# A change to a kernel

A Trainium2 kernel in raw Bass for eight cores. Each change is traced through the code before it is run; then its result is given, and at the end why.

## The inputs

The reference program's inputs, by name, type and shape, before any split over the cores:

~~~text
x: float32 [32, 128, 128]
ctx_1024: float32 [32, 120, 128]
itok_BxS2_0_2047: int32 [32, 120]
mask_SxS2_ik1: int32 [128, 120]
mask_1x1xSxS2_ik0: int32 [1, 1, 128, 120]
L0_xattn_Wq: float32 [128, 128]
L0_xattn_bq: float32 [128]
L0_xattn_Wk: float32 [128, 128]
L0_xattn_bk: float32 [128]
L0_xattn_Wv: float32 [128, 128]
L0_xattn_bv: float32 [128]
L0_xattn_Wp: float32 [128, 128]
L0_xattn_bp: float32 [128]
L0_ffn_fast_b: float32 [16, 16]
L0_ffn_w_fc: float32 [512, 128]
L0_ffn_w_proj: float32 [128, 512]
L0_ffn_u: float32 [512, 16]
L0_ffn_v: float32 [16, 128]
L0_ffn_gate: float32 []
L1_xattn_Wq: float32 [128, 128]
L1_xattn_Wk: float32 [128, 128]
L1_xattn_Wv: float32 [128, 128]
L1_ffn_Wg: float32 [128, 8]
L1_ffn_gamma: float32 [8, 128]
L1_ffn_beta: float32 [8, 128]
L1_ffn_W1: float32 [8, 128, 512]
L1_ffn_b1: float32 [8, 512]
L1_ffn_W2: float32 [8, 512, 128]
L1_ffn_b2: float32 [8, 128]
L2_xattn_Wq: float32 [8, 8]
L2_xattn_Wk: float32 [8, 8]
L2_xattn_Wv: float32 [8, 8]
L2_xattn_Wo: float32 [128, 128]
L2_xattn_bo: float32 [128]
L2_ffn_norm_g: float32 [128]
L2_ffn_norm_b: float32 [128]
L2_ffn_slot_g: float32 [128]
L2_ffn_slot_b: float32 [128]
L2_ffn_scale: float32 [1]
L2_ffn_slot_embeds: float32 [16, 64, 128]
L2_ffn_Wg: float32 [16, 128, 256]
L2_ffn_bg: float32 [16, 256]
L2_ffn_Wu: float32 [16, 128, 256]
L2_ffn_bu: float32 [16, 256]
L2_ffn_Wd: float32 [16, 256, 128]
L2_ffn_bd: float32 [16, 128]
L3_xattn_Wq: float32 [128, 128]
L3_xattn_bq: float32 [128]
L3_xattn_Wk: float32 [128, 128]
L3_xattn_bk: float32 [128]
L3_xattn_Wv: float32 [128, 128]
L3_xattn_bv: float32 [128]
L3_xattn_Wo: float32 [128, 128]
L3_xattn_bo: float32 [128]
L3_ffn_scale: float32 [128]
L3_ffn_centroids: float32 [8, 128]
L3_ffn_up_w: float32 [8, 128, 512]
L3_ffn_down_w: float32 [8, 256, 128]
~~~

## The kernel

This version passes the check below. Parts that the changes do not touch are left out, as marked.

~~~python
from contextlib import ExitStack
import numpy as np
import concourse.bass as bass
from concourse import mybir
F32 = mybir.dt.float32
BF16 = mybir.dt.bfloat16
F16 = mybir.dt.float16
I32 = mybir.dt.int32
ALU = mybir.AluOpType
ACT = mybir.ActivationFunctionType
AX = mybir.AxisListType
NCORES = 8
NBATCH, N, D = 32, 128, 128
S2 = 120
NB = NBATCH // NCORES
T = NB * N
H, HD = 16, 8
E1, F1 = 8, 512
E2, SL2, F2 = 16, 64, 256
NS = E2 * SL2
# ... lines 21 to 24 left out
WS = 16.0
# ... lines 26 to 39 left out
KEEP, N_KEEP = columns(rank=E1, selh=H, sel=E1, v1=D, wg1=E1, gamma=E1, beta=E1, b2=E1, b1=4 * E1, norm_g=1,
                       norm_b=1, slot_g=1, slot_b=1, scale3=1, bd=E2, cent=E3, bgu=4 * E2, bq3=1, bk3=1)
# ... lines 42 to 49 left out
per("a1", mv=9, rs=3, xn=3 * NB, xn_ps=3, xnt=3, xb=1, kv_ps=2, k=2, vv=1, kexp=1, kn=3, q_ps=1, q=3, exp=1, qk=3,
    kvs_ps=2, qt_ps=1, kvm=1, qt=1, num_ps=2, o=3, ot_ps=1, ot=1, proj_ps=1, x=2, h_ps=4, relu=4, sq=4, dn_ps=1,
    v1_ps=1, v1_sb=1, t_ps=1, t_sb=1, s_ps=1, nm=2, p=1, pt_ps=1, pt=1, pv_ps=1, done=1)
per("at", mv=3, rs=1, xn=NB, xn_ps=2, xnt=2, xb=1, q_ps=2, qh=2, ql=2, qx_ps=2 * NK, qe=NK // 2 + NK, qf=NK // 2, s1_ps=NB * NJ, mx=NB * (NJ + 1),
    mxt_ps=NB, nh=NB, nm=NB, s2_ps=UNITS, exp=2 * UNITS, etl=UNITS - LAST, etd=LAST, pv_ps=UNITS, on=2 * NB, ot_ps=3, ot=3, proj_ps=3, done=3)
per("mn", mv=4, rs=2, xh=NB, xh_ps=1)
per("my", xn=NB)
per("m1", xx=1, xn_ps=1, xht=2, xlo=1, sc_ps=1, top=22, e2=1, cw_ps=1, cwt=1, cb_ps=E1, cbc=E1, ring=4 * E1,
# ... lines 58 to 64 stand in the diff
CHUNK, PIECE = 2048, 512
SPLIT = 3 * E2 * F2 + 2 * E3 * F3 + E3 * F3
PIECES = SPLIT // PIECE
PREP = dict(
    pool=("ones", "k2l", "va2", "va2", "betas", "wpj", "slot_rs", "slot_xn", "w1g", "va3", "va3", "w1g"),
# ... lines 70 to 73 left out
    tensor=("tiny_ps", "a1w_ps", "sums_ps", "low_ps", "bda_ps", "o2_ps", "betar_ps", "k3_ps", "ke2_ps", "ke2_ps", "beta_ps", "ke2_ps", "ke2_ps",
            "ke3_ps", "ke3_ps", "ke3_ps", "ke3_ps", "v3_ps", "set_ps", "set_ps"))
def pieces(e, c):
    counts = {(i, j): 2 if j == 2 else 1 for i in range(1, E1 + 1) for j in range(4) if (i, j) > (1, 0)}
    first = sum(n for step, n in counts.items() if step < (e, c))
# ... lines 79 to 87 stand in the diff
    def v(name, k):
        return PER[name] * RUN.get(stage, {}).get(name[:2], 0) + k
    return v
def build(nc, t, out):
    ctx = ExitStack()
    with ctx:
# ... lines 94 to 97 left out
        sem = semaphores("", PER)
# ... lines 99 to 109 left out
        WG = sb("WG", [D, E2, F2])
        WU = sb("WU", [D, E2, F2])
        WD = sb("WD", [128, E2, F2 // 128, D])
# ... lines 113 to 116 left out
        SET = sb("SET", [D, NS])
# ... lines 118 to 143 left out
        BUS = sb("BUS", [128, 2 * E2])
# ... lines 145 to 148 left out
        SGB = sb("SGB", [D, 2])
# ... lines 150 to 154 left out
        ONB = sb("ONB", [2, 128], BF16)
# ... lines 156 to 158 left out
        X = sb("X", [128, NB, D])
# ... lines 160 to 162 left out
        VA = dict(a2=sb("VA2", [S2, NB, H, 2 * (HD + 1)], F16), a3=sb("VA3", [S2, NB, H, 2 * (HD + 1)], F16))
# ... lines 164 to 192 left out
        R1 = aa(0, 1024, 2, T)
        R2 = aa(1024, 2048, 4, T)
# ... lines 195 to 202 left out
        MHT = sb("MHT", [128, NB, D])
        CWT = sb("CWT", [2 * E1, T], F16)
        MF = sb("MF", [128, 2, NB])
        SMALL = sb("SMALL", [128, 13, NB, E1])
# ... lines 207 to 210 left out
        CBC = ma(0, 2048, 4, T)
        HID = ma(4480, 2048, 4, T)
        YT = aa(0, 512)
        ACC = ma(6656, 512, NB, N)
        SLS = ma(0, 4096).bitcast(F16).rearrange("p (e a n) -> p e a n", e=E2, a=2)
        SLT = [m.rearrange("p (a n) -> p a n", a=2) for m in (ANT[:, :, :].rearrange("p b n -> p (b n)"), ma(6176, 512))]
        ES = ma(0, 8 * NB * (D + 1), 8, NB, D + 1)
# ... lines 218 to 224 stand in the diff
        MXS = ma(6688, 512, NB, N)
        NMT = ma(6688, 256).bitcast(BF16)
        NMB = ED[4]
        CTT = aa(0, 4096, 8, NB * N).rearrange("p k (b n) -> p k b n", b=NB)
        HLF = SMALL[:, 0:1].rearrange("p a b e -> p (a b e)")[:, 0:2 * NB].rearrange("p (b a) -> p b a", b=NB)
        MX4 = SM4[:, 0, :]
        MXH = SM4[:, 1, :].bitcast(BF16)[:, 0:NB]
# ... lines 232 to 255 left out
        def piece(p):
# ... lines 257 to 263 left out
            dst = whole[:, n * p:n * p + n, :]
# ... lines 265 to 276 left out
        ABS = SET[:, :].rearrange("p (a f) -> p a f", a=2)
        HALF = aa(3584, 1024, 2, F0)
        SCL = [m[:, :, :].rearrange("p b n -> p (b n)") for m in (MH, MHT)]
# ... lines 280 to 289 left out
        PS = ctx.enter_context(nc.psum_tensor("PS", [128, 8, 512], F32))
        def bank(k, lo=0, hi=512, rows=128):
            return PS[0:rows, k, lo:hi]
        def half4(k):
            return PS[:, k, 0:2 * N].rearrange("p (b n) -> p b n", b=2)
# ... lines 295 to 301 stand in the diff
        def _(pool):
            def rstd(v, fam, j=0):
                if fam == "mn":
                    pool.wait_ge(sem["mn_mv"], v("mn_mv", 3))
# ... lines 306 to 310 left out
            pool.memset(ONB[:, :], 1.0)
# ... lines 312 to 320 left out
            pool.tensor_tensor(X[:, :, :], X[:, :, :], BC[:, BP0, :].unsqueeze(1).to_broadcast([128, NB, D]),
                               ALU.add).then_inc(sem["a1_xb"], 1)
            def split(stage, src):
                high, low = (VA[stage][:, :, :, at:at + HD].rearrange("p b h d -> p (b h) d") for at in (0, HD + 1))
# ... lines 325 to 328 left out
                pool.tensor_tensor(low, src, high, ALU.subtract).then_inc(by(made), 1)
            pool.wait_ge(loaded["ct"], 16)
            pool.wait_ge(*ready("k2h"))
            pool.tensor_tensor(KHL["a2"][:, 1, :], CT[:, :, :].rearrange("p b n -> p (b n)"), KHL["a2"][:, 0, :],
                               ALU.subtract).then_inc(by("k2l"), 1)
# ... lines 334 to 336 left out
            def step(ins):
                own[0] += 1
                ins.then_inc(chain["pool"], 1)
                pool.wait_ge(chain["pool"], own[0])
# ... lines 341 to 347 left out
            w, half, scale = mid("pj"), HALF[:, 1, :], SCL[1]
# ... lines 349 to 352 left out
            pool.tensor_tensor(WPJ[:, :, :].rearrange("p c d -> p (c d)"), half, scale, ALU.mult).then_inc(by("wpj"), 1)
# ... lines 354 to 370 left out
            def attention(stage, bias):
# ... lines 372 to 374 left out
                pool.tensor_tensor(X[:, :, :], X[:, :, :], BC[:, bias, :].unsqueeze(1).to_broadcast([128, NB, D]),
                                   ALU.add).then_inc(sem["at_xb"], 1)
                for u in range(UNITS - LAST):
# ... lines 378 to 380 left out
                    pool.tensor_tensor(ETL[u % 3][0:S2], ET[u % 2][0:S2], ETH[u % 3][0:S2], ALU.subtract).then_inc(sem["at_etl"], 1)
            def m1():
# ... lines 383 to 386 left out
                for s in range(M1N):
                    if s == 3:
                        pool.wait_ge(sem["my_xn"], v("my_xn", NB))
                        pool.tensor_tensor(X[:, :, :], X[:, :, :], AN[:, :, :], ALU.add).then_inc(sem["m1_xx"], 1)
            def m2():
                v = turn("m2")
                rstd(v, "mn")
                for s in range(M2N):
# ... lines 395 to 401 left out
                    if j == 0 and 0 <= k < 8:
                        pool.wait_ge(sem["m2_high"], v("m2_high", k + 1))
                        dst = SLS[:, 2 * k:2 * k + 2, :, :]
                        pool.tensor_tensor(dst[:, :, 1, :], SLT[k % 2], dst[:, :, 0, :], ALU.subtract).then_inc(sem["m2_low"], 1)
                    e, j = divmod(s - M2E, 3)
                    n = 2 * e + j - 1
                    if j < 2 and 0 <= n < 2 * E2:
                        pool.wait_ge(sem["m2_high"], v("m2_high", 8 + n + 1))
                        dst = HTS[n // 2 % 2][:, n % 2, :, :]
                        pool.tensor_tensor(dst[:, 1, :], HT[n // 2 % 2][:, n % 2, :], dst[:, 0, :], ALU.subtract).then_inc(sem["m2_low"], 1)
            def m3():
                v = turn("m3")
                rstd(v, "mn")
                for s in range(M3N):
                    if s == 3:
                        pool.wait_ge(sem["my_xn"], v("my_xn", NB))
                        pool.tensor_tensor(X[:, :, :], X[:, :, :], AN[:, :, :], ALU.add).then_inc(sem["m3_xx"], 1)
                    n, j = divmod(s - 11, 2)
                    n -= 1
                    if j == 0 and 0 <= n < 2 * E3:
                        pool.wait_ge(sem["m3_high"], v("m3_high", n + 1))
                        pool.tensor_tensor(HMS[n % 4][:, 1, :], HM[n % 2], HMS[n % 4][:, 0, :], ALU.subtract).then_inc(sem["m3_low"], 1)
# ... lines 424 to 429 left out
        def _(act):
            def copy(dst, src, name):
                act.activation(dst, src, ACT.Copy).then_inc(sem[name], 1)
# ... lines 433 to 439 left out
            act.activation(kq, kq, ACT.Exp).then_inc(sem["a1_kexp"], 1)
# ... lines 441 to 449 left out
            act.activation(QK[:, 0, :, :], QK[:, 0, :, :], ACT.Exp).then_inc(sem["a1_exp"], 1)
# ... lines 451 to 454 left out
            act.activation(HALF[:, 1, :], SCL[1], ACT.Copy, scale=0.5).then_inc(by("half"), 1)
# ... lines 456 to 488 left out
            act.activation(AQT[:, :, :], bank4(1), ACT.Copy, scale=float(D) ** -0.5).then_inc(sem["a1_t_sb"], 1)
# ... lines 490 to 499 left out
            for k in range(2):
                act.wait_ge(*ready("set_ps", k + 1))
                act.activation(SET[:, 512 * k:512 * k + 512], bank(5 + k), ACT.Identity, bias=SGB[:, 1:2],
                               scale=SGB[:, 0:1]).then_inc(by("set"), 1)
            def attention(stage):
                v = turn(stage)
                def after(name, k=1):
                    act.wait_ge(sem["at_" + name], v("at_" + name, k))
# ... lines 508 to 532 left out
                for u in range(UNITS):
# ... lines 534 to 537 left out
                    act.activation(ET[u % 2][0:S2].rearrange("p (a h) n -> p a (h n)", a=2), src, ACT.Exp,
                                   scale=float(HD) ** -0.5).then_inc(sem["at_exp"], 1)
# ... lines 540 to 543 left out
                    act.activation(ETH[u % 3][0:S2].rearrange("p (a h) n -> p a (h n)", a=2), src, ACT.Exp,
                                   scale=float(HD) ** -0.5).then_inc(sem["at_exp"], 1)
# ... lines 546 to 551 left out
            def m1():
                v = turn("m1")
                for s in range(M1N):
# ... lines 555 to 559 left out
                    if s >= 11:
# ... lines 561 to 572 left out
                        for p in pieces(e, c):
# ... lines 574 to 576 left out
                            act.activation(high_half, src, ACT.Copy, scale=WS).then_inc(by("wh"), 1)
                        if (e, c) == (1, 0):
                            act.wait_ge(sem["m1_top"], v("m1_top", 14))
                            act.activation(SM4[:, 3, :], SM4[:, 2, :], ACT.Exp).then_inc(sem["m1_e2"], 1)
                        if (e, c) == (2, 0):
                            act.wait_ge(sem["m1_cw_ps"], v("m1_cw_ps", 1))
                            copy(CWT[:, :], bank(3, 0, T, 2 * E1), "m1_cwt")
# ... lines 584 to 589 left out
            def m2():
                v = turn("m2")
                def after(name, k=1):
                    act.wait_ge(sem["m2_" + name], v("m2_" + name, k))
                for s in range(M2N):
                    if s == 0:
                        act.wait_ge(sem["mn_xh_ps"], v("mn_xh_ps", 1))
                        act.activation(MHT[:, :, :], bank4(0), ACT.Identity, bias=vec("norm_b"),
                                       scale=vec("norm_g")).then_inc(sem["m2_xpt"], 1)
                    e, j = divmod(s - M2E, 3)
                    n = 2 * e + j - 1
                    if j < 2 and 0 <= n < 2 * E2:
                        after("ht", n + 1)
                        if n >= 4:
                            after("dn_ps", n // 2 - 1)
                        act.activation(HTS[n // 2 % 2][:, n % 2, 0, :], HT[n // 2 % 2][:, n % 2, :], ACT.Copy).then_inc(sem["m2_high"], 1)
                    if 0 <= e < E2 and j < 2:
# ... lines 607 to 613 stand in the diff
                        after("dn_ps", f + 1)
                        if f >= 4:
                            after("es_ps", f // 2 - 1)
                        act.activation(EO[f // 2 % 2][:, :, SL2 * (f % 2):SL2 * (f % 2) + SL2],
                                       bank(6, 0, 256).rearrange("p (b s) -> p b s", b=NB), ACT.Identity, scale=WS ** -2,
                                       bias=vec("bd", f)).then_inc(sem["m2_eo"], 1)
                    if j == 1 and e % 2 == 0 and 4 <= e <= E2 + 2:
# ... lines 621 to 623 left out
                        copy(ES[:, k, :, 0:D], bank4(7), "m2_es")
                    k, j = divmod(s - 2, 2)
                    if j == 0 and 0 <= k < 8:
                        after("mx", k + 1)
                        if k >= 5:
                            after("pd_ps", k - 4)
                        for b in range(NB):
                            last = act.activation(ED[k % 5][:, b, :], bank(LOGITS[k % 4], 128 * b, 128 * b + 128), ACT.Exp,
                                                  bias=NM2[:, k, b:b + 1], accum_out=ZZ2[:, k, b:b + 1])
                        last.then_inc(sem["m2_ex"], 1)
                    k, j = divmod(s - 7, 2)
                    if j == 0 and 0 <= k < 8:
                        after("pd_ps", k + 1)
                        if k >= 2:
                            after("sl_ps", k - 1)
                        copy(PD[k % 2][:, :, :], bank4(TURNED), "m2_pd")
                    k, j = divmod(s - 11, 2)
# ... lines 641 to 660 stand in the diff
                for s in range(M3N):
                    if s == 4:
                        act.wait_ge(sem["mn_xh_ps"], v("mn_xh_ps", 1))
                        act.activation(MHT[:, :, :], bank4(1), ACT.Copy, scale=vec("scale3")).then_inc(sem["m3_xpt"], 1)
                        act.activation(SQT[:, :, :], bank4(1), ACT.Square, scale=vec("scale3")).then_inc(sem["m3_xpt"], 1)
                        act.activation(MHS[:, 0, :], bank(1), ACT.Copy, scale=vec("scale3")).then_inc(sem["m3_xpt"], 1)
                    if s == 8:
                        act.wait_ge(sem["m3_oh_ps"], v("m3_oh_ps", 1))
                        copy(OHT[0:E3, :], bank(3, 0, T, E3), "m3_oht")
                    e, j = divmod(s - 11, 4)
                    if 0 <= e < E3 and j % 2 == 0:
# ... lines 672 to 675 left out
                        act.activation(SG[n % 2], bank(UPS[2 * n % 5]), ACT.Tanh, scale=0.5 / WS).then_inc(sem["m3_silu"], 1)
                    n, j = divmod(s - 11, 2)
# ... lines 678 to 683 left out
                    if s == M3N - 3:
                        act.wait_ge(sem["m3_dn_ps"], v("m3_dn_ps", 2 * E3))
                        act.activation(YT3[:, :, :], bank4(4), ACT.Copy, scale=0.5 * WS ** -2).then_inc(sem["m3_yt"], 1)
# ... lines 687 to 692 left out
        def _(dve):
            own = [0]
            def step(ins):
                own[0] += 1
                ins.then_inc(chain["vector"], 1)
                dve.wait_ge(chain["vector"], own[0])
            def stats(v, fam, j, x, eps=None, begun=False):
# ... lines 700 to 709 left out
                if fam == "mn":
                    dve.tensor_scalar(MF[:, 0, :], AMV[:, :, 1], 1.0 + eps, eps * LN_EPS, ALU.mult,
                                      ALU.add).then_inc(sem["mn_mv"], 1)
                dve.tensor_scalar(AVE[:, :], AMV[:, :, 1], LN_EPS, None, ALU.add).then_inc(sem[f"{fam}_mv"], 1)
# ... lines 714 to 718 left out
            def low(k):
                dve.wait_ge(*ready("w1h", k + 1))
                half = slice(E1 // 2 * k, E1 // 2 * k + E1 // 2)
                dve.tensor_tensor(W1S[:, half, F1:2 * F1], W1G, W1S[:, half, 0:F1], ALU.subtract).then_inc(by("w1l"), 1)
            def a1():
                v = turn("a1")
                x = X
                def after(name, k=1):
                    dve.wait_ge(sem["a1_" + name], k)
# ... lines 728 to 735 left out
                dve.tensor_tensor(kq, bank4(3, 128, S2), BC[0:S2, BK0, :].unsqueeze(1).to_broadcast([S2, NB, D]),
                                  ALU.add).then_inc(sem["a1_k"], 1)
                after("k", 1)
                step(dve.tensor_reduce(high, heads, AX.X, ALU.max))
                dve.tensor_tensor(heads, heads, high.unsqueeze(2).to_broadcast([S2, 64, HD]), ALU.subtract).then_inc(sem["a1_k"], 1)
                after("kv_ps", 2)
                dve.wait_ge(*ready("ones"))
                dve.tensor_tensor(VV[0:S2, :, 0:D], bank4(0, 128, S2), BC[0:S2, BV0, :].unsqueeze(1).to_broadcast([S2, NB, D]),
                                  ALU.add).then_inc(sem["a1_vv"], 1)
# ... lines 745 to 747 left out
                dve.tensor_tensor(q, bank4(2), BC[:, BQ0, :].unsqueeze(1).to_broadcast([128, NB, D]), ALU.add).then_inc(sem["a1_q"], 1)
                after("q", 1)
                dve.tensor_reduce(QKM[:, 0:64], qheads, AX.X, ALU.max).then_inc(sem["a1_q"], 1)
                after("q", 2)
                dve.tensor_tensor(qheads, qheads, QKM[:, 0:64].unsqueeze(2).to_broadcast([128, 64, HD]),
                                  ALU.subtract).then_inc(sem["a1_q"], 1)
                after("kexp")
                dve.tensor_reduce(total, heads, AX.X, ALU.add).then_inc(sem["a1_kn"], 1)
# ... lines 756 to 758 left out
                dve.tensor_reduce(QKS[:, 0:64], qheads, AX.X, ALU.add).then_inc(sem["a1_qk"], 1)
# ... lines 760 to 802 left out
                dve.tensor_tensor(OO[:, :, :], OO[:, :, :], QK[:, 0, :, :], ALU.add).then_inc(sem["a1_o"], 1)
# ... lines 804 to 808 left out
                dve.scalar_tensor_tensor(WFC[:, :], bank(7), GATE, ABS[:, 0, :], ALU.mult, ALU.add).then_inc(by("wfc"), 1)
# ... lines 810 to 813 left out
                dve.tensor_tensor(x[:, :, :], bank4(3), x[:, :, :], ALU.add).then_inc(sem["a1_x"], 1)
# ... lines 815 to 825 left out
                dve.tensor_scalar(SRS, SMV[:, :, 1], LN_EPS, None, ALU.add).then_inc(by("slot_mv"), 1)
# ... lines 827 to 841 left out
                dve.scalar_tensor_tensor(KHL["a3"][:, 1, :], bank(7, 0, NB * S2), vec("bk3"), KHL["a3"][:, 0, :], ALU.add,
                                         ALU.subtract).then_inc(by("k3l"), 1)
# ... lines 844 to 848 left out
                dve.tensor_tensor(x[:, :, :], bank4(1), x[:, :, :], ALU.add).then_inc(sem["a1_x"], 1)
# ... lines 850 to 856 left out
                dve.tensor_tensor(SS[:, :, :], bank4(3, S2), MB1[:, :].unsqueeze(1).to_broadcast([128, NB, S2]),
                                  ALU.add).then_inc(sem["a1_nm"], 1)
                after("nm", 1)
                dve.tensor_reduce(NM1[:, :], SS[:, :, :], AX.X, ALU.max, negate=True).then_inc(sem["a1_nm"], 1)
                low(0)
                dve.wait_ge(*ready("v3_ps"))
                dve.tensor_tensor(V32[0:S2], bank4(4, D, S2), BC[0:S2, BV3, :].unsqueeze(1).to_broadcast([S2, NB, D]),
                                  ALU.add).then_inc(by("v3"), 1)
# ... lines 865 to 871 left out
            def attention(stage, prev):
                v = turn(stage)
                x = X
                def after(name, k=1):
                    dve.wait_ge(sem["at_" + name], v("at_" + name, k))
# ... lines 877 to 879 left out
                for h in range(2):
                    after("qh", h + 1)
                    at = slice(2 * N * h, 2 * N * h + 2 * N)
                    if stage == "a2":
                        dve.tensor_tensor(QHL[:, 1, at], bank((1, 7)[h], 0, 2 * N), QHL[:, 0, at], ALU.subtract).then_inc(sem["at_ql"], 1)
                    else:
                        dve.scalar_tensor_tensor(QHL[:, 1, at], bank((1, 7)[h], 0, 2 * N), vec("bq3"), QHL[:, 0, at], ALU.add,
                                                 ALU.subtract).then_inc(sem["at_ql"], 1)
# ... lines 888 to 897 left out
                def highest(b, r):
                    for i in (2 * r, 2 * r + 1):
                        j, n = ORDER[i], NJ * b + i
                        after("s1_ps", n + 1)
                        dve.tensor_reduce(MX[:, b, NK * j:NK * j + NK], bank(n % 2 + (6 if (b, r) == (0, 1) else 0), 0, NK * S2).rearrange("p (h k) -> p h k", h=NK),
                                          AX.X, ALU.max, negate=True).then_inc(sem["at_mx"], 1)
                highest(0, 0)
                for b in range(NB):
# ... lines 906 to 912 left out
                    dve.scalar_tensor_tensor(NMX[:, b, :], HI[:, b % 2, :], NEGL[:, :], bank(6, 0, N), ALU.mult,
                                             ALU.add).then_inc(sem["at_nm"], 1)
# ... lines 915 to 918 left out
                for u in range(UNITS - LAST, UNITS):
                    after("exp", 2 * u + 2)
                    after("pv_ps", u - 2)
                    dve.tensor_tensor(ETL[u % 3][0:S2], ET[u % 2][0:S2], ETH[u % 3][0:S2], ALU.subtract).then_inc(sem["at_etd"], 1)
# ... lines 923 to 926 left out
                dve.tensor_tensor(x[:, 0:2, :], half4(1), x[:, 0:2, :], ALU.add).then_inc(sem["at_done"], 1)
# ... lines 928 to 931 left out
                for b, k in ((2, 3), (3, 0)):
                    after("proj_ps", b)
                    dve.tensor_tensor(x[:, b, :], bank(k, 0, N), x[:, b, :], ALU.add).then_inc(sem["at_done"], 1)
# ... lines 935 to 949 left out
            def m1():
                v = turn("m1")
                x = X
                def after(name, k=1):
                    dve.wait_ge(sem["m1_" + name], v("m1_" + name, k))
# ... lines 955 to 957 left out
                for s in range(M1N):
                    head(s, v, x, 1e-6, "a1_done")
                    if s == 4:
                        after("xht", 1)
                        flat = MHT[:, :, :].rearrange("p b n -> p (b n)").bitcast(F16)
                        dve.tensor_tensor(flat[:, T:2 * T], bank(1), flat[:, 0:T], ALU.subtract).then_inc(sem["m1_xlo"], 1)
# ... lines 964 to 982 left out
                    if s == 8:
# ... lines 984 to 992 left out
                        dve.tensor_tensor(CWF[:, :, E1:2 * E1], SMALL[:, 12], CWH, ALU.subtract).then_inc(sem["m1_top"], 1)
                    if s == 9:
                        low(1)
                    for p in pieces(*divmod(s - 11, 4)):
                        dve.wait_ge(*ready("wh", p + 1))
                        src, high_half, low_half = piece(p)
                        dve.scalar_tensor_tensor(low_half, src, WS, high_half, ALU.mult, ALU.subtract).then_inc(by("wl"), 1)
                    if s >= 11 + 7 and (s - 11) % 4 == 3:
# ... lines 1001 to 1005 left out
                        dst = ACC[:, :, :].rearrange("p b n -> p (b n)") if e == 0 else YT[:, :]
                        dve.scalar_tensor_tensor(dst, bank((4, 0)[e % 2]), vec("b2", e), CBC[:, e % 4, :],
                                                 ALU.add, ALU.mult).then_inc(sem["m1_t"], 1)
                        if e:
                            after("t", e + 1)
                            dve.tensor_tensor(ACC[:, :, :].rearrange("p b n -> p (b n)"), ACC[:, :, :].rearrange("p b n -> p (b n)"),
                                              YT[:, :], ALU.add).then_inc(sem["m1_acc"], 1)
                    if s == M1N - 1:
                        after("y_ps")
                        after("xx")
                        dve.tensor_tensor(x[:, :, :], bank4(5), x[:, :, :], ALU.add).then_inc(sem["m1_done"], 1)
            def m2():
                v = turn("m2")
                x = X
                def after(name, k=1):
                    dve.wait_ge(sem["m2_" + name], v("m2_" + name, k))
                for s in (0, 2):
                    head(s, v, x, LN_EPS, None, alone=False)
                for s in range(M2N):
# ... lines 1025 to 1033 stand in the diff
                        after("lt_ps", k + 1)
# ... lines 1035 to 1043 stand in the diff
                        dve.reciprocal(RZ2[:, k, :], ZZ2[:, k, :]).then_inc(sem["m2_rz"], 1)
                    k, j = divmod(s - 9, 2)
                    if j == 0 and 0 <= k < 8:
                        after("sl_ps", k + 1)
                        if k >= 2:
                            after("low", k - 1)
# ... lines 1050 to 1068 stand in the diff
                step(last)
                for b in range(NB):
                    at = (D + 1) * (b % 2)
                    last = dve.scalar_tensor_tensor(x[:, b, :], bank(2 + b // 2, at, at + D), NR2[:, b:b + 1],
                                                    x[:, b, :], ALU.mult, ALU.add)
                last.then_inc(sem["m2_done"], 1)
            def m3():
                v = turn("m3")
                x = X
                def after(name, k=1):
                    dve.wait_ge(sem["m3_" + name], v("m3_" + name, k))
# ... lines 1080 to 1082 left out
                for s in range(M3N):
                    head(s, v, x, 1e-6, None)
                    if s == 6:
                        after("ds_ps")
                        link(dve.tensor_tensor(SMALL[:, 0], bank(2, 0, NB * E3).rearrange("p (b e) -> p b e", b=NB),
                                               CSB[:, :].unsqueeze(1).to_broadcast([128, NB, E3]), ALU.add), 1)
                        link(dve.tensor_reduce(SM4[:, 0, :], SMALL[:, 0], AX.X, ALU.min), 2)
# ... lines 1090 to 1093 left out
                        link(dve.tensor_reduce(SM4[:, 1, :], SMALL[:, 2], AX.X, ALU.max), 5)
# ... lines 1095 to 1097 left out
                        dve.tensor_tensor(MHS[:, 1, :], MHT[:, :, :].rearrange("p b n -> p (b n)"), MHS[:, 0, :],
                                          ALU.subtract).then_inc(sem["m3_top"], 1)
                    for e in range(E3):
                        if s == max(10, 11 + 4 * e - 4):
# ... lines 1102 to 1105 left out
                            dve.tensor_tensor(XM[e % 2], MHS, bank(e % 2).unsqueeze(1).to_broadcast([128, 2, T]), ALU.mult).then_inc(sem["m3_xm"], 1)
                    e, j = divmod(s - 11, 4)
                    if 0 <= e < E3 and j % 2 == 0:
# ... lines 1109 to 1115 left out
                        dve.scalar_tensor_tensor(HM[n % 2], bank(UPS[(2 * n + 1) % 5]), 1.0 / WS, SG[n % 2], ALU.mult, ALU.mult).then_inc(sem["m3_hm"], 1)
                    if s == M3N - 1:
                        after("y_ps")
                        after("xx")
                        dve.tensor_tensor(x[:, :, :], bank4(5), x[:, :, :], ALU.add).then_inc(sem["m3_out"], 1)
# ... lines 1121 to 1127 left out
        def _(pe):
# ... lines 1129 to 1142 left out
            def warm(k, n):
                for _ in range(n):
                    mm(bank(k), SELX[:, SEL_QH, 0, :], SELX[:, SEL_QH, :, :], start=True, stop=True)
            def thrice(dst, w, cols, at, src, start, stop):
                mm(dst, w[:, at:at + 128], src[:, 0, :], start=start, stop=False)
                mm(dst, w[:, at:at + 128], src[:, 1, :], start=False, stop=False)
                return mm(dst, w[:, cols + at:cols + at + 128], src[:, 0, :], start=False, stop=stop)
            def a1():
                def after(name, k=1):
                    pe.wait_ge(sem["a1_" + name], k)
# ... lines 1153 to 1166 left out
                def keys(stage, k):
                    dst = bank(KEY_BANKS[stage][k], 0, NB * S2)
                    mm(dst, SELX[:, SEL_KH, k, :], KHL[stage][:, 0, :], start=True, stop=False)
                    mm(dst, SELX[:, SEL_KL, k, :], KHL[stage][:, 1, :], start=False, stop=True).then_inc(by(f"ke{stage[1]}_ps"), 1)
# ... lines 1171 to 1269 left out
                for k, done in enumerate((3, 4)):
                    pe.wait_ge(*ready("ke2", done))
# ... lines 1272 to 1277 left out
                for k, done in enumerate((1, 2)):
                    pe.wait_ge(*ready("ke3", done))
# ... lines 1280 to 1295 left out
                def after(name, k=1):
                    pe.wait_ge(sem["at_" + name], v("at_" + name, k))
# ... lines 1298 to 1432 left out
            def m1():
                v = turn("m1")
                def after(name, k=1):
                    pe.wait_ge(sem["m1_" + name], v("m1_" + name, k))
                for s in range(M1N):
# ... lines 1438 to 1458 left out
                    if s >= 11:
                        e, c = divmod(s - 11, 4)
                        if e < E1:
# ... lines 1462 to 1468 left out
                            high, low = (W1S[:, e, F1 * l + 128 * c:F1 * l + 128 * c + 128] for l in range(2))
                            mm(bank(5 + n % 3), high, flat[:, 0:T], start=True, stop=False)
                            mm(bank(5 + n % 3), high, flat[:, T:2 * T], start=False, stop=False)
                            mm(bank(5 + n % 3), low, flat[:, 0:T], start=False, stop=True).then_inc(sem["m1_up_ps"], 1)
# ... lines 1473 to 1492 left out
                        flip(5, ACC).then_inc(sem["m1_y_ps"], 1)
            def m2():
                v = turn("m2")
                def after(name, k=1):
# ... lines 1497 to 1503 stand in the diff
                    k, j = divmod(s, 2)
                    if j == 0 and k < 8:
                        if k >= 4:
                            after("ex", k - 3)
                            after("mx", k - 3)
                        mm(bank(LOGITS[k % 4]), SET[:, 128 * k:128 * k + 128], MHT[:, :, :], start=True,
                           stop=True).then_inc(sem["m2_lt_ps"], 1)
                    k, j = divmod(s - 7, 2)
                    if j == 0 and 0 <= k < 8:
                        after("ed", k + 1)
                        if k:
                            after("pd", k)
                        flip(TURNED, ED[k % 5]).then_inc(sem["m2_pd_ps"], 1)
                    k, j = divmod(s - 9, 2)
                    if j == 0 and 0 <= k < 8:
                        after("pd", k + 1)
                        if k >= 2:
                            after("sl", k - 1)
# ... lines 1522 to 1524 left out
                    e, j = divmod(s - M2E, 3)
                    if 2 <= e <= E2 + 1 and j == 0:
                        f = e - 2
                        after("low", 8 + 2 * f + 2)
                        if f:
                            after("eo", f)
                        for c in range(2):
                            last = thrice(bank(6, 0, 256), WDS[:, f, :], F2, 128 * c, HTS[f % 2][:, c, :, :], c == 0, c == 1)
                        last.then_inc(sem["m2_dn_ps"], 1)
                    if s == M2E:
# ... lines 1535 to 1548 stand in the diff
                        after("eo", 2 * k + 2)
                        if k:
                            after("es", k)
                        flip(7, EO[k % 2]).then_inc(sem["m2_es_ps"], 1)
                    if s == M2X:
                        after("mx", 8)
                        flip(5, MXS).then_inc(sem["m2_turn_ps"], 1)
                    if s == M2X + 2:
                        after("less", 3)
# ... lines 1558 to 1575 stand in the diff
                            after("ctt", 8)
                            for b in range(NB):
                                at = (D + 1) * (b % 2)
                                last = mm(bank(2 + b // 2, at, at + D + 1), CTT[:, k, b, :], ES[:, k, b, :],
                                          start=(k == 0 and b % 2 == 0), stop=(k == 7 and b % 2 == 1))
                            last.then_inc(sem["m2_cm_ps"], 1)
            def m3():
                v = turn("m3")
                OHT = CWT.bitcast(BF16)
                def after(name, k=1):
                    pe.wait_ge(sem["m3_" + name], v("m3_" + name, k))
                def mask(e):
                    mm(bank(e % 2), IDB[0:E3, e:e + 1].to_broadcast([E3, 128]), OHT[0:E3, :], start=True,
                       stop=True).then_inc(sem["m3_mk_ps"], 1)
                for s in range(M3N):
# ... lines 1591 to 1597 stand in the diff
                        for b in range(NB):
                            dst = bank(2, E3 * b, E3 * b + E3)
                            mm(dst, MHT[:, b, :], CM2[:, :], start=True, stop=False)
                            last = mm(dst, SQT[:, b, :], ONE[:, 0:E3], start=False, stop=True)
                        last.then_inc(sem["m3_ds_ps"], 1)
                    if s == 7:
                        warm(6, 6)
# ... lines 1605 to 1610 left out
                    if s == 10:
                        for e in range(2):
                            mask(e)
                        warm(6, 5)
# ... lines 1615 to 1617 left out
                    e, j = divmod(s - 11, 4)
# ... lines 1619 to 1645 left out
        def _(sp):
            def load(name, dst):
                sp.dma_start(dst, t[name]).then_inc(loaded[name], 16)
# ... lines 1649 to 1667 left out
            sp.dma_start(out, X[:, :, :]).then_inc(sem["m3_stored"], 16)
# ... lines 1669 to 1730 left out
~~~

## The check

Each version is built for the chip and then run in the instruction-level simulator with its race detector on. The run must end, and the outputs must be finite and agree with the reference within bounds. A version can fail by a data race, a semaphore race, a deadlock, NaN or inf, wrong values, a read of memory that it has not written, or a refusal by the build. The simulator fills memory that was never written with NaN and refuses most reads of bytes that still belong to an earlier tile.

## Change 1, to the kernel above

~~~diff
--- before.py
+++ after.py
@@ -58,7 +58,7 @@
     up_ps=4 * E1, dn_ps=4 * E1, t=E1, acc=E1 - 1, y_ps=1, done=1)
 per("m2", xpt=1, lt_ps=8, ex=8, rz=8, ed=8, pd_ps=8, pd=8, sl_ps=8, sl=8,
     gu_ps=2 * E2, gelu=2 * E2, ht=2 * E2, high=8 + 2 * E2, low=8 + 2 * E2, dn_ps=E2, eo=E2, es_ps=8, es=8,
-    mx=8, turn_ps=2, less=7, nmt=2, l_ps=5, ctt=8, cm_ps=8, done=1)
+    mx=8, turn_ps=2, less=11, nmt=2, l_ps=1, ctt=8, cm_ps=8, done=1)
 per("m3", xx=1, xpt=3, ds_ps=1, top=7, oh_ps=1, oht=1, mk_ps=E3, xm=E3, up_ps=2 * E3,
     silu=2 * E3, sg=2 * E3, hm=2 * E3, high=2 * E3, low=2 * E3, dn_ps=2 * E3, yt=1, y_ps=1, out=1, stored=1)
 RUN = dict(a2=dict(at=0), a3=dict(at=1), m1=dict(mn=0, my=0), m2=dict(mn=1), m3=dict(mn=2, my=1))
@@ -79,9 +79,9 @@
     return range(min(first, PIECES), min(first + counts.get((e, c), 0), PIECES))
 M3LAG = 3
 M1N = 11 + 4 * (E1 + 1) + 2
-M2X = 17
+M2X = 16
 M2C = M2X + 4
-M2E = M2C + 8
+M2E = M2C + 6
 M2N = M2E + 3 * (E2 + 3) + 2
 M3N = 11 + 4 * E3 + 2 * M3LAG + 1
 def turn(stage):
@@ -218,7 +218,7 @@
         ED = [ma(4128 + 512 * i, 512, NB, N) for i in range(4)] + [AN]
         PD = [AQT, aa(4096, 512, NB, N)]
         GL = [m.rearrange("p (j n) -> p j n", j=2) for m in (ma(4128, 512), AN[:, :, :].rearrange("p b n -> p (b n)"))]
-        GU = ((4, 5), (0, 1))
+        GU = ((2, 3),) + ((0, 1), (4, 5)) * (E2 // 2)
         HT = [m.rearrange("p (j n) -> p j n", j=2) for m in (ma(6688, 512), ANT[:, :, :].rearrange("p b n -> p (b n)"))]
         HTS = [ma(4640 + 512 * i, 512).bitcast(F16).rearrange("p (j a n) -> p j a n", j=2, a=2) for i in range(2)]
         EO = [ma(5664 + 512 * i, 512, NB, 2 * SL2) for i in range(2)]
@@ -295,7 +295,7 @@
         def bank4(k, n=128, rows=128):
             return PS[0:rows, k, 0:4 * n].rearrange("p (b n) -> p b n", b=4)
         LOGITS, TURNED, SLOTS = (0, 1, 4, 7), 2, (3, 6)
-        OVER_SLOTS = (6, 7, 4, 5, 2, 3, 0, 1)
+        OVER_SLOTS = (0, 1, 4, 5, 6, 7, 2, 3)
         KEY_BANKS = dict(a2=(5, 4, 5, 4), a3=(5, 4, 5, 4))
         block = ctx.enter_context(nc.Block())
         @block.gpsimd
@@ -607,7 +607,7 @@
                         after("gu_ps", 2 * e + j + 1)
                         if e >= 2:
                             after("ht", 2 * (e - 2) + j + 1)
-                        act.activation(GL[e % 2][:, j, :], bank(GU[e % 2][j], 0, 256), ACT.Gelu, scale=1.0 / WS,
+                        act.activation(GL[e % 2][:, j, :], bank(GU[e][j], 0, 256), ACT.Gelu, scale=1.0 / WS,
                                        bias=vec("bgu", 2 * e + j)).then_inc(sem["m2_gelu"], 1)
                     if 2 <= e <= E2 + 1 and j == 0:
                         f = e - 2
@@ -641,20 +641,19 @@
                     if j == 0 and 0 <= k < 8:
                         after("sl", k + 1)
                         act.activation(SLS[:, 2 * k:2 * k + 2, 0, :], SLT[k % 2], ACT.Copy).then_inc(sem["m2_high"], 1)
-                    if s == M2X + 3:
+                    if s == M2X + 2:
                         after("turn_ps", 2)
                         copy(NMT[0:2, 0:T], bank(5, 0, T, 2), "m2_nmt")
-                    if 0 <= s - M2C < 8:
-                        k = OVER_SLOTS[s - M2C]
-                        if s == M2C:
+                    i, j = divmod(s - M2C, 2)
+                    if j == 0 and 0 <= i < 3:
+                        if i == 0:
                             after("l_ps")
                             after("pd_ps", 5)
                             copy(NMB[:, :, :], bank4(5), "m2_nmt")
-                        if k < 4:
-                            after("l_ps", s - M2C - 2)
-                        else:
-                            after("less", 3 + s - M2C + 1)
-                        act.activation(CTT[:, k, :, :], bank4(LOGITS[k % 4]) if k < 4 else CTT[:, k, :, :], ACT.Exp).then_inc(sem["m2_ctt"], 1)
+                        for n in ((0, 1), (2, 3), (4, 5, 6, 7))[i]:
+                            k = OVER_SLOTS[n]
+                            after("less", 3 + n + 1)
+                            act.activation(CTT[:, k, :, :], CTT[:, k, :, :], ACT.Exp).then_inc(sem["m2_ctt"], 1)
             def m3():
                 v = turn("m3")
                 OHT = CWT.bitcast(BF16)
@@ -1025,9 +1024,11 @@
                     e, j = divmod(s - M2E, 3)
                     if 0 <= e < E2 and j < 2:
                         after("gelu", 2 * e + j + 1)
+                        if e == 1:
+                            after("low", 8)
                         if e >= 2:
                             after("low", 8 + 2 * (e - 2) + j + 1)
-                        dve.scalar_tensor_tensor(HT[e % 2][:, j, :], bank(GU[e % 2][j], 256, 512), BUS[:, 2 * e + j:2 * e + j + 1],
+                        dve.scalar_tensor_tensor(HT[e % 2][:, j, :], bank(GU[e][j], 256, 512), BUS[:, 2 * e + j:2 * e + j + 1],
                                                  GL[e % 2][:, j, :], ALU.add, ALU.mult).then_inc(sem["m2_ht"], 1)
                     k, j = divmod(s - 1, 2)
                     if j == 0 and 0 <= k < 8:
@@ -1035,9 +1036,19 @@
                         if k:
                             after("mx", k)
                         dve.tensor_reduce(NM2[:, k, :], bank4(LOGITS[k % 4]), AX.X, ALU.max, negate=True)
-                        last = dve.tensor_copy(MXS[:, :, :], bank4(0)) if k == 0 else \
+                        if 2 <= k < 5:
+                            step(dve.tensor_tensor(MXS[:, :, :], CTT[:, k - 1, :, :], CTT[:, 0, :, :] if k == 2 else MXS[:, :, :], ALU.max))
+                        last = dve.tensor_copy(CTT[:, k, :, :], bank4(LOGITS[k])) if k < 4 else \
                             dve.tensor_tensor(MXS[:, :, :], bank4(LOGITS[k % 4]), MXS[:, :, :], ALU.max)
                         last.then_inc(sem["m2_mx"], 1)
+                    if s == M2X:
+                        after("turn_ps", 1)
+                        dve.tensor_reduce(MX4, bank4(5), AX.X, ALU.max, negate=True).then_inc(sem["m2_less"], 1)
+                        after("less", 1)
+                        dve.tensor_tensor(MXH, MX4, MX4, ALU.max).then_inc(sem["m2_less"], 1)
+                        after("less", 2)
+                        dve.tensor_tensor(HLF[:, :, 0], MXH, MXH, ALU.max)
+                        dve.tensor_tensor(HLF[:, :, 1], MX4, MXH, ALU.subtract).then_inc(sem["m2_less"], 1)
                     k, j = divmod(s - 3, 2)
                     if j == 0 and 0 <= k < 8:
                         after("ex", k + 1)
@@ -1050,19 +1061,15 @@
                         dve.tensor_scalar(SLT[k % 2].rearrange("p a (b s) -> p b a s", b=NB),
                                           bank4(SLOTS[k % 2]).rearrange("p b (a s) -> p b a s", a=2), vec("norm_g"), vec("norm_b"),
                                           ALU.mult, ALU.add).then_inc(sem["m2_sl"], 1)
-                    if s == M2X + 1:
-                        after("turn_ps", 1)
-                        dve.tensor_reduce(MX4, bank4(5), AX.X, ALU.max, negate=True).then_inc(sem["m2_less"], 1)
-                        after("less", 1)
-                        dve.tensor_copy(MXH, MX4).then_inc(sem["m2_less"], 1)
-                        after("less", 2)
-                        dve.tensor_copy(HLF[:, :, 0], MXH)
-                        dve.tensor_tensor(HLF[:, :, 1], MX4, MXH, ALU.subtract).then_inc(sem["m2_less"], 1)
                     if 0 <= s - M2C < 4:
-                        if s == M2C:
-                            after("nmt", 2)
-                        k = OVER_SLOTS[s - M2C]
-                        dve.tensor_tensor(CTT[:, k, :, :], bank4(LOGITS[k % 4]), NMB[:, :, :], ALU.add).then_inc(sem["m2_less"], 1)
+                        after("l_ps", 1)
+                        after("ex", 8)
+                        for n in (2 * (s - M2C), 2 * (s - M2C) + 1):
+                            k = OVER_SLOTS[n]
+                            if n == 2:
+                                after("nmt", 2)
+                            pair = (bank4(LOGITS[k % 4]), NMB[:, :, :]) if k >= 4 else (bank4(5), CTT[:, k, :, :])
+                            dve.tensor_tensor(CTT[:, k, :, :], *pair, ALU.add).then_inc(sem["m2_less"], 1)
                 after("cm_ps", 8)
                 for h in range(2):
                     last = dve.reciprocal(NR2[:, 2 * h:2 * h + 2], PS[:, 2 + h, 0:2 * (D + 1)].rearrange("p (b n) -> p b n", b=2)[:, :, D])
@@ -1497,7 +1504,7 @@
                     pe.wait_ge(sem["m2_" + name], v("m2_" + name, k))
                 for s in range(M2N):
                     if s == 0:
-                        warm(5, 9)
+                        warm(5, 4)
                         turned(0, MH, "mn_xh", v("mn_xh", 1)).then_inc(sem["mn_xh_ps"], 1)
                         pe.wait_ge(*ready("set", 2))
                         after("xpt")
@@ -1535,14 +1542,18 @@
                         pe.wait_ge(*ready("wl", PIECES))
                     if 0 <= e < E2 and j < 2:
                         if e == 0 and j == 0:
-                            after("low", 8)
-                            after("ctt", 5)
+                            after("pd", 8)
+                            after("sl", 7)
+                        if e % 2 == 0 and j == 0:
+                            after("low", e // 2 + 1)
                         if e == 1:
-                            after("ctt", 8)
+                            after("less", 7)
+                        if e == 2:
+                            after("less", 11)
                         if e >= 2:
                             after("ht", 2 * (e - 2) + j + 1)
                         for i, w in enumerate((WGS, WUS)):
-                            last = thrice(bank(GU[e % 2][j], 256 * i, 256 * i + 256), w[:, e, :], F2, 128 * j, SLS[:, e, :, :], True, True)
+                            last = thrice(bank(GU[e][j], 256 * i, 256 * i + 256), w[:, e, :], F2, 128 * j, SLS[:, e, :, :], True, True)
                         last.then_inc(sem["m2_gu_ps"], 1)
                     if j == 1 and e % 2 == 0 and 4 <= e <= E2 + 2:
                         k = (e - 4) // 2
@@ -1558,18 +1569,9 @@
                         for b in range(NB):
                             last = pe.transpose(bank(5, 128 * b, 128 * b + 128, 2), HLF[:, b, :], IDN)
                         last.then_inc(sem["m2_turn_ps"], 1)
-                    i = s - M2C
-                    if 0 <= i < 8:
-                        k = OVER_SLOTS[i]
-                        dst = bank(LOGITS[k % 4])
-                        if i == 0:
-                            after("nmt")
-                            mm(bank(5), ONB[:, :], NMT[0:2, 0:T], start=True, stop=True).then_inc(sem["m2_l_ps"], 1)
-                            after("ex", 8)
-                        if k < 4:
-                            after("less", 3 + i - 3)
-                            mm(dst, SET[:, 128 * k:128 * k + 128], MHT[:, :, :], start=True, stop=False)
-                            mm(dst, ONB[:, :], NMT[0:2, 0:T], start=False, stop=True).then_inc(sem["m2_l_ps"], 1)
+                    if s == M2C:
+                        after("nmt")
+                        mm(bank(5), ONB[:, :], NMT[0:2, 0:T], start=True, stop=True).then_inc(sem["m2_l_ps"], 1)
                     for k in range(8):
                         if s == M2E + 6 * k + 16:
                             after("es", k + 1)
@@ -1591,7 +1593,7 @@
                     if s == 5:
                         pe.wait_ge(*ready("cents", 1))
                     if s == 3:
-                        warm(5, 9)
+                        warm(5, 5)
                         turned(1, MH, "mn_xh", v("mn_xh", 1)).then_inc(sem["mn_xh_ps"], 1)
                     if s == 5:
                         after("xpt", 2)
~~~

### Trace

1. The hunks, in order.
 - Counts: `less` goes 7 to 11 and `l_ps` 5 to 1.
 - Steps: M2X=16, M2C=20, M2E=26.
 - `GU` becomes a list of 17 pairs: e=0 banks (2,3), odd e (0,1), even e from 2 (4,5). `OVER_SLOTS` becomes (0,1,4,5,6,7,2,3).
 - ACT: gelu indexes `GU[e]`; the NMT copy is at s=18; the CTT exps are grouped at s=20, 22, 24.
 - DVE: `after("low", 8)` at e=1; logits k<4 are copied to CTT; the running max goes into MXS with `step`; the turn block is at s=16; CTT adds run two per step at s=20..23.
 - PE: shorter warms; new waits before the gate matmuls; one broadcast matmul to bank 5 replaces the recomputed logits.

2. Is the maximum complete and ordered? At k=0 and k=1 DVE copies banks 0 and 1 to CTT[0] and CTT[1]. At k=2, after mx 2, `step` forms MXS = max(CTT[1], CTT[0]), then CTT[2] is copied. At k=3 CTT[2] is folded in. At k=4 CTT[3] is folded in, `step` waits for it, and bank 0 (logits 4) is folded in. k=5..7 fold banks 1, 4, 7, each behind `after("mx", k)`. All eight blocks enter, and each dependent read has a wait. mx still totals 8.

3. Do early CTT writes hit live bytes? CTT is aa 0..4096. PD[1] starts at aa 4096, so those two are disjoint. YT (aa 0..512) is written and read by DVE in m1, before `m1_done`. The first copy follows `m2_lt_ps`, which follows `xpt`, and so the finished m1 result. R1 and R2 also name this area, but their uses are in lines left out. Nothing printed is still live there.

4. Turn chain. PE at s=16 waits mx 8 and flips MXS to bank 5. DVE at s=16 waits turn_ps 1 and makes less 1, 2, 3, with a wait between each dependent pair. `tensor_tensor(MXH, MX4, MX4, ALU.max)` gives the same bf16 value as a copy, and all its operands are in SBUF. PE at s=18 waits less 3 and transposes HLF. ACT at s=18 waits turn_ps 2 and writes NMT over MXS bytes, which the flip has already read. PE at s=20 waits nmt 1 and writes bank 5, giving l_ps 1.

5. Can this order deadlock? DVE at s=16 needs PE through s=16. That needs pd 4 (ACT s=13), ed 5 (rz 5 at DVE s=11) and sl 2 (DVE s=11), all earlier. PE s=17 needs pd 5 and sl 3; PE s=19 needs pd 6 (ACT s=17) and sl 4 (DVE s=15). DVE s=21 needs nmt 2 from ACT s=20, which waits only on l_ps 1 and pd_ps 5. ACT s=20 needs less 5 from DVE s=20; s=22 needs less 7 from DVE s=21; s=24 needs less 11 from DVE s=23. DVE s=23 needs sl_ps 8, fed by pd 8 (ACT s=21). No printed cycle. The Pool lines that issue ed are left out.

6. Are the CTT values right? n=0 and 1 add bank 5 to CTT[0] and CTT[1]; n=2..5 add NMB to banks 0, 1, 4, 7, which hold logits 4..7 after ex 8; n=6 and 7 finish CTT[2] and CTT[3]. Bank 5 holds the negated maximum from its two bf16 halves, as the former matmul added. Each add has one PSUM operand. ACT's exp for n waits less n+4, so n=7 waits 11, the declared total.

7. Bank 5 at s=20: DVE waits l_ps 1 and ex 8, then reads bank 5 for n=0. ACT waits l_ps 1 and pd_ps 5, then reads bank 5 for NMB. `after("nmt", 2)` comes only at n=2. Does anything order the two reads? Nothing does. The Trainium skill's PSUM page says ScalarE and VectorE reads of one bank × quadrant collide on silicon, reads against reads included. The before version had DVE wait for nmt 2 first. Neither access writes, so simulated values and ordinary hazard ordering are unaffected. Whether the race detector counts two reads as a bank conflict cannot be seen here. This stays a real risk.

8. New GU banks. e=0 writes bank 2 after pd 8 (all TURNED reads) and bank 3 after sl 7 (k=6 is its last use). e=1 writes banks 0 and 1 after less 7, which covers k=4 and k=5. e=2 writes banks 4 and 5 after less 11, covering k=6 and the last bank-5 reads. Later pairs are two experts apart and wait `ht` 2(e-2)+j+1. The first cm matmul reuses banks 2 and 3 at s=42, behind es 1, whose chain runs through eo 2, dn_ps 2 and low 12, so ht of e=0 and e=1 is finished.

9. SBUF sharing with the earlier start. GL[0] is ED[0], last turned at k=5; pd 8 covers it. HTS overlaps ED[1] to ED[3]; the same wait covers them through gelu and ht. GL[1] is AN, also NMB, read by DVE until less 9. PE's less 7 alone is short, but ACT waited less 11 at s=24, before its own gelu at s=29. HT[0] overlaps NMT, read before l_ps 1. HT[1] is ANT, also SLT[0], which Pool reads until low 7; the added `after("low", 8)` closes that.

10. SLS reads: e=0 and 1 wait low 1, e=2 and 3 low 2, up to e=14 with low 8, and Pool's k-th low covers experts 2k and 2k+1. This relies on Pool finishing its eight SLS lows before the first HT low at s=27. ACT makes SLS high 8 at s=25, before HT high 9 at s=27. Pool's SLS offset is left out; within one step its SLS block stands first. Any offset up to 13 keeps the order.

11. Removed waits: `ctt` 5 and 8 on PE guarded banks that ACT no longer reads for the exps; less 7 and 11 stand in. ctt still totals 8 for the final combine.

12. Weighing: data hazards, counts and values close. The riskiest access is DVE's n=0 read of bank 5 beside ACT's NMB copy, which collides on silicon if the two overlap. Since both are reads, the forecast leans to a pass, with a bank conflict under B as the main alternative and the unseen Pool offset a smaller one. For written data the riskiest case is the GL[1] write over NMB, closed by ACT's `after("less", 3 + n + 1)` at n=7.

Verdict before the run: it passes the check (chance of passing: 63 in 100).

### Result

The version failed with a data race.

~~~text
PsumBankConflict: PSUM bank conflict (core 0): DVE READ(PS) and the earlier Activation READ(PS) both use PSUM bank 5, partitions 0-31, and nothing orders them: the earlier instruction is Activation instruction #201 and engine DVE is only synchronized with Activation instructions through #198.
Prior Instruction I-728 : ACT Activation wait:S[m2_pd_ps]>=5 out=[dt.float32@AN_set:[[512, 128], [1, 512]]] in=[dt.float32@PS_set+2560:[[4096, 128], [1, 512]], 0, 1, 0] func=ActivationFunctionType.Copy  update:S[m2_nmt]++1
Current Instruction I-1762 : DVE TensorTensor wait:S[m2_ex]>=8 out=[dt.float32@AA_set:[[4640, 128], [1, 512]]] in=[dt.float32@PS_set+2560:[[4096, 128], [1, 512]], dt.float32@AA_set:[[4640, 128], [1, 512]]] op=AluOpType.add  update:S[m2_less]++1
~~~

## Trying a fix

Step 7 of the trace already found this fault: `PS_set+2560` is bank 5, the Activation read (#201, I-728) is the `NMB` copy behind `m2_pd_ps>=5`, and I-1762 is DVE's n=0 add behind `m2_ex>=8`. DVE's knowledge ends at #198, so `after("nmt", 2)` must come before n=0.

~~~diff
--- before.py
+++ after.py
@@ -1067,5 +1067,5 @@
                         for n in (2 * (s - M2C), 2 * (s - M2C) + 1):
                             k = OVER_SLOTS[n]
-                            if n == 2:
+                            if n == 0:
                                 after("nmt", 2)
                             pair = (bank4(LOGITS[k % 4]), NMB[:, :, :]) if k >= 4 else (bank4(5), CTT[:, k, :, :])
~~~

With the wait at n=0, both DVE reads of bank 5 before n=2, and the two at the end, follow the copy into `NMB`. No count changes. ACT reaches that copy at s=20 on `l_ps` 1 and `pd_ps` 5, neither needing DVE beyond s=17, so no cycle appears. Printed waits close the other bank reuses. What remains is a second fault hidden behind this one, in the left-out Pool offset or the early `CTT` bytes. Chance of passing: 87 in 100.

The patched version passed the check.

The pass confirms that holding n=0 behind the `NMB` copy ends the conflict and closes no wait cycle. The patched version was not run on a chip. The patch cures the fault and gives up the freedom of the n=0 and n=1 adds to run beside that copy. The opposite order, ACT waiting for `less` 5 before the copy, is another place to mend, and no run tested it.

## Why change 1 failed

Two engines' accesses to one PSUM bank and quadrant conflict when nothing orders them, reads against reads included. The rule comes from the Trainium skill's PSUM page and from the message.

Before the change, `after("nmt", 2)` at `s == M2C` held every add behind the `NMB` copy.

If the accesses overlap on a chip, that page reports `PSUM_COLLISION`, with colliding reads mostly returning wrong data. Whether they would overlap there was not run.

The trace in hindsight. Step 7 found the exact pair. It said "Neither access writes, so simulated values and ordinary hazard ordering are unaffected", and left open whether the detector counts two reads. The PSUM page it cited counts reads against reads. The printed waits had already settled that nothing ordered the copy before n=0.

The earlier `if s == M2C: after("nmt", 2)` was the clue. The change put `after("l_ps", 1)` in its place while making n=0 and n=1 read bank 5, which the earlier adds did not read. Step 12 therefore ranked a fault found in the code below a pass.

Step 9 also has a wrong overlap. `HTS` covers 4640 to 5664, which is `ED[1]` and `ED[2]`; `ED[3]` begins at 5664 and shares with `EO[0]`. Its wait still holds.

The other risk the trace named, the unseen Pool offset, did not show in the run of the patched version.

To carry over. When a change makes two of TensorE, ScalarE and VectorE access one PSUM bank in the same quadrant, look for waits that order the two accesses, and count their absence as a bank conflict even where both accesses are reads.
